# A change to a kernel

A Trainium2 kernel in raw Bass. Each change is traced through the code before it is run; then its result is given, and at the end why.

## The inputs

From the reference program:

~~~python
kernel_name = 'mk_decoder_postln_d2_seqx_r8_f2d658'
~~~

The reference program's inputs, by name, type and shape:

~~~text
x: float32 [4, 256, 256]
ctx_512: float32 [4, 256, 64]
L0_attn_slope_rate: float32 [16, 1, 1]
L0_attn_W_qkvu: float32 [1024, 256]
L0_attn_W_out: float32 [256, 256]
L0_xattn_W_k: float32 [64, 64]
L0_xattn_b_k: float32 [64]
L0_xattn_ln_gamma: float32 [256]
L0_xattn_ln_beta: float32 [256]
L0_ffn_W_router: float32 [256, 8]
L0_ffn_W_gate: float32 [256, 688]
L0_ffn_W_up: float32 [256, 688]
L0_ffn_W_down: float32 [688, 256]
L0_ffn_sA_gate: float32 [256, 8]
L0_ffn_sB_gate: float32 [8, 688]
L0_ffn_sA_up: float32 [256, 8]
L0_ffn_sB_up: float32 [8, 688]
L0_ffn_sA_down: float32 [688, 8]
L0_ffn_sB_down: float32 [8, 256]
L0_ffn_A_gate: float32 [8, 256, 8]
L0_ffn_B_gate: float32 [8, 8, 688]
L0_ffn_A_up: float32 [8, 256, 8]
L0_ffn_B_up: float32 [8, 8, 688]
L0_ffn_A_down: float32 [8, 688, 8]
L0_ffn_B_down: float32 [8, 8, 256]
L0_ffn_expert_bias: float32 [8]
L1_attn_w_norm: float32 [256]
L1_attn_W_in: float32 [256, 1024]
L1_attn_conv_w: float32 [4, 512]
L1_attn_conv_b: float32 [512]
L1_attn_W_xp: float32 [512, 160]
L1_attn_W_dt: float32 [128, 512]
L1_attn_b_dt: float32 [512]
L1_attn_A_log: float32 [512, 16]
L1_attn_D: float32 [512]
L1_attn_W_out: float32 [512, 256]
L1_ffn_router_w: float32 [16, 256]
L1_ffn_w_gate: float32 [16, 256, 176]
L1_ffn_w_up: float32 [16, 256, 176]
L1_ffn_w_down: float32 [16, 176, 256]
L1_ffn_sh_gate: float32 [256, 704]
L1_ffn_sh_up: float32 [256, 704]
L1_ffn_sh_down: float32 [704, 256]
L1_ffn_sh_gate_w: float32 [256, 1]
~~~

## The kernel

This version passes the check below. Parts that the changes do not touch are left out, as marked.

~~~python
from contextlib import ExitStack
import concourse.bass as bass
from concourse import mybir
F32 = mybir.dt.float32
BF16 = mybir.dt.bfloat16
ALU = mybir.AluOpType
ACT = mybir.ActivationFunctionType
AX_X = mybir.AxisListType.X
P = 128
B, S, D = 4, 256, 256
TT, KT = S // P, D // P
H0, HD0 = 16, 16
# ... lines 13 to 17 left out
DI, NS, DTR, NCONV = 512, 16, 128, 4
DT = DI // P
NK = NS // 2
NSTEP = 2 * NK
RING = 5
HQ, HKV, HD1 = 32, 8, 8
HG = HQ // HKV
E1, TOP1, IE, ISH = 16, 4, 176, 704
# ... lines 26 to 32 stand in the diff
V_WN, V_CW, V_CB, V_BDT, V_D, V_ALOG, V_BK, V_BCS, V_END = 0, 2, 18, 22, 26, 30, 94, 95, 96
R_GAMMA, R_BETA, R_BK, R_EB, R_SLOPE, R_END = 0, 256, 512, 576, 584, 600
PAIRS = [f"at{i}" for i in range(H0 // 2)]
FFN_G = [f"fg{m}" for m in range(MT0)]
STEPS = [f"s{n}" for n in range(NSTEP)]
BMAX = [f"bm{i}" for i in range(HQ // 2)]
BG = [f"bg{g}{c}" for g in range(HKV) for c in "ab"]
# ... lines 40 to 46 stand in the diff
         "s11": 1, "u2": 1}
AFTER_POOL = {"load": 4, "qkv": 4, "at0": 2, "at4": 5, "at7": 1, "ob": 10, "xb": 2, "fa2": 14, "fg2": 1, "fg5": 1,
              "fd2": 2, "fd3": 2, "m2": 2, "m4": 2, "d3": 2, "s2": 2, "s4": 3, "s5": 1, "s6": 1, "s7": 2, "s8": 1,
              "s9": 2, "s10": 2, "s12": 2, "s15": 1}
AFTER_PE = {"load": 2, "qkv": 1, "at1": 1, "at2": 2, "at3": 1, "at4": 2, "at5": 1, "at6": 1, "at7": 7, "oa": 2, "ob":
            4, "xa": 1, "xb": 1, "xc": 3, "xd": 5, "fa1": 2, "fa3": 1, "fg0": 1, "fg1": 1, "fg2": 2, "fg4": 1, "fg5":
            1, "fd1": 1, "fd2": 1, "fd3": 2, "m1": 1, "m2": 2, "m5": 1, "d1": 1, "d2": 2, "d3": 1, "d4": 1, "s3": 2,
            "s4": 1, "s5": 3, "s6": 1, "s7": 2, "s8": 1, "s9": 2, "s10": 1, "s11": 1, "s12": 1}
AFTER_DVE = {"load": 2, "at0": 1, "at1": 1, "at2": 1, "at3": 1, "at4": 2, "at5": 2, "at6": 1, "at7": 7, "oa": 2, "ob":
             1, "xa": 2, "xb": 4, "xc": 4, "xd": 1, "fa2": 1, "fa3": 4, "fg1": 3, "fg2": 1, "fd1": 2, "fd2": 2, "fd3":
# ... lines 57 to 63 stand in the diff
    for ph in FRONT:
        out += [("F", ph)] + [("B", next(back)) for _ in range(after.get(ph, 0))]
    return out
class Steps:
    def __init__(self, sem, known, ahead):
        self.sem, self.known, self.ahead = sem, known, ahead
        self.number, self.count, self.seen = {}, 0, 0
# ... lines 71 to 76 left out
        self.count = 0
    def step(self, name=None):
        self.count += 1
        if name is not None:
            self.number[name] = self.count
        return self.sem
    def at(self, name, b):
        number = self.known["number"][name] if self.known else 1
        return self.sem, b * self.total + (number + self.base)
    def last(self, b):
        return self.sem, b * self.total + (self.count + self.base)
    def end(self, b):
        return self.sem, b * self.total + (self.total + self.base)
def build(nc, ins, out, known):
    ctx = ExitStack()
    with ctx:
        def sb(name, shape, dt=F32):
            return ctx.enter_context(nc.sbuf_tensor(name, shape, dt))
# ... lines 95 to 113 left out
        m1 = KT * 2 * DI
        m2 = m1 + DT * (DTR + 2 * NS)
        m3 = m2 + DI
# ... lines 117 to 120 left out
        wr1 = sb("wr1", [P, KT, E1 + 1])
        mw = sb("mw", [P, MW_RING, 3 * D])
        ident = sb("ident", [P, P])
        ident_bf = sb("ident_bf", [P, P], BF16)
        pick = sb("pick", [P, 32], BF16)
        headmask = sb("headmask", [P, 8])
        ones = sb("ones", [P, 1])
        minus_half = sb("minus_half", [P, 4])
        idle_v, idle_g = sb("idle_v", [P, 1]), sb("idle_g", [P, 1])
        vec = sb("vec", [P, V_END])
        a_neg = sb("a_neg", [P, DT * NS])
# ... lines 132 to 138 stand in the diff
        kv = sb("kv", [P, TT, CD])
        vz = sb("vz", [P, TT, H0, 32])
        xp = sb("xp", [P, TT, D])
        xa = sb("xa", [P, TT, D])
        xb = sb("xb", [P, TT, D])
# ... lines 144 to 157 left out
        u2 = sb("u2", [P, DT, S])
        sres = sb("sres", [P, DT, S])
        delta = sb("delta", [P, DT, S])
        du = sb("du", [P, DT, S])
        bcp = sb("bcp", [P, S], BF16)
# ... lines 163 to 205 left out
        ao = q_t[:, :, :].rearrange("p h t -> p (h t)").bitcast(F32).rearrange("p (g t) -> p g t", g=HKV)
# ... lines 207 to 213 left out
        rsb = sb("rsb", [P, TT])
        smb = sb("smb", [P, 16])
        lg1 = sb("lg1", [P, TT, E1 + 1])
        pr1 = sb("pr1", [P, TT, E1 + 8])
# ... lines 218 to 232 stand in the diff
            return bank[:, :].rearrange("p (t n) -> p t n", t=2)
        def halfword(bank):
            return bank[:, :].bitcast(BF16)
        names = ["pe_front", "act_front", "dve_front", "pool_front", "pe_back", "act_back", "dve_back", "pool_back"]
        steps = {n: Steps(sem(n), known.get(n), n.endswith("back")) for n in names}
        pf, af, df, gf, pb, ab, db, gb = (steps[n] for n in names)
        consts_in = sem("consts_in")
        weights_in = sem("weights_in")
        l0_in, f_in = sem("l0_in"), sem("f_in")
        x_in = sem("x_in")
        c_in = sem("c_in")
        mw_in = [sem(f"mw_in{i}") for i in range(MW_RING)]
        nm_in = [sem(f"nm_in{i}") for i in range(2)]
        out_done = sem("out_done")
# ... lines 247 to 253 stand in the diff
        def run(eng, front, back, begin_f, begin_b, order):
            def fresh():
                for n in begin_f + begin_b:
                    n.begin()
            for ph in FRONT:
                front(0, ph)
            for b in range(1, B):
                fresh()
                for stream, ph in order:
                    (front if stream == "F" else back)(b if stream == "F" else b - 1, ph)
            fresh()
            for ph in BACK:
                back(B - 1, ph)
            fresh()
# ... lines 268 to 273 left out
            r = n % RING
            if r == 4:
                return hb5
            return hb[:, r, :, :]
        def rep_bank(k):
            return 2 if k in (0, 2) else 3
        def later(b):
            return b > 0
        @block.sync
        def _(sp):
            sp.dma_start(arena[:, 0:C_END], ins["consts"]).then_inc(consts_in, 16)
            sp.dma_start(rows[:, :], ins["rows"]).then_inc(consts_in, 16)
            sp.dma_start(vec[:, :], ins["vec"]).then_inc(consts_in, 16)
            sp.dma_start(wk[:, :], ins["wk"]).then_inc(consts_in, 16)
            def load(b):
                row = bass.ds(b, 1)
                sp.dma_start(w_l0, ins["w_l0"]).then_inc(l0_in, 16)
                sp.dma_start(x_tok[:, :, :], ins["x_tok"][row].rearrange("o p t n -> p (o t) n")).then_inc(x_in, 16)
                sp.dma_start(x_t[:, :, :], ins["x_t"][row].rearrange("o p t n -> p (o t) n")).then_inc(x_in, 16)
                sp.dma_start(ctx_t[:, :], ins["ctx_t"][row].rearrange("o p n -> (o p) n")).then_inc(x_in, 16)
            def front(b, ph):
                if ph == "ob":
                    sp.wait_ge(*pf.at("wo", b))
                    sp.dma_start(w_f, ins["w_f"]).then_inc(f_in, 16)
                    if later(b):
                        sp.wait_ge(*gf.at("k_split", b - 1))
                    sp.dma_start(c_tok[:, :, :], ins["c_tok"][bass.ds(b, 1)].rearrange("o p t n -> p (o t) n"))\
                        .then_inc(c_in, 16)
                if ph == "m5" and b < B - 1:
                    sp.wait_ge(*pf.at("down", b))
                    sp.wait_ge(*df.at("x_tok_read", b))
                    load(b + 1)
            def back(b, ph):
                if ph == "bq1":
                    sp.wait_ge(*pb.at(f"down{MT1 - 1}", b - 1))
                    for m in range(MW_RING):
                        sp.dma_start(mw[:, m, :], ins["w_moe"][m]).then_inc(mw_in[m], 16)
                if ph in BE and BE.index(ph) + MW_RING < MT1:
                    m = BE.index(ph)
                    sp.wait_ge(*pb.at(f"down{m}", b))
                    sp.dma_start(mw[:, m % MW_RING, :], ins["w_moe"][m + MW_RING])\
                        .then_inc(mw_in[m % MW_RING], 16)
                if ph == "bout":
                    sp.wait_ge(*db.at("y", b))
                    sp.dma_start(out[bass.ds(b, 1)].rearrange("o (t p) n -> p (o t) n", p=P), x5[:, :, :])\
                        .then_inc(out_done, 16)
            load(0)
# ... lines 321 to 327 stand in the diff
                for stream, ph in ORDER:
                    (front if stream == "F" else back)(b if stream == "F" else b - 1, ph)
            for stream, ph in ORDER:
                (front if stream == "F" else back)(B - 1 if stream == "F" else B - 2, ph)
            for ph in BACK:
                back(B - 1, ph)
            sp.wait_ge(out_done, 16 * B)
        @block.gpsimd
        def _(pool):
            g = nc.gpsimd
            g.memset(vz[:, :, :, :], 0.0).then_inc(init, 1)
            g.memset(ones[:, :], 1.0).then_inc(init, 1)
            g.memset(minus_half[:, :], -0.5).then_inc(init, 1)
            g.memset(bi0[:, :, :], NEG).then_inc(init, 1)
            g.memset(tr0[:, :, :], NEG).then_inc(init, 1)
# ... lines 343 to 356 stand in the diff
            def settle():
                g.tensor_tensor(idle_g[:, :], ones[:, :], ones[:, :], ALU.mult).then_inc(gf.step(), 1)
            def rsqrt(dst, src, wait, steps_, name):
                pool.wait_ge(*wait)
                g.tensor_tensor(dst, src, minus_half[:, 0:src.shape[-1]], ALU.pow).then_inc(steps_.step(name), 1)
            def scan_input(b, n):
# ... lines 363 to 367 left out
                if n == 0:
                    for i in range(2):
                        g.tensor_tensor(state(0)[:, i, :].rearrange("p (s t) -> p s t", s=2),
                                        du[:, i, :].unsqueeze(1).to_broadcast([P, 2, S]),
                                        b_rep[:, 0, :].rearrange("p (s t) -> p s t", s=2), ALU.mult)\
                            .then_inc(gf.step(f"dbu0_{i}"), 1)
# ... lines 374 to 376 left out
                g.tensor_tensor(state(n).rearrange("p d (s t) -> p d s t", s=2),
# ... lines 378 to 380 left out
                    .then_inc(gf.step(f"dbu{n}"), 1)
            def pair_sum(b, n):
                pool.wait_ge(*df.at(f"hc{n}", b))
                h = state(n)
                g.tensor_tensor(h[:, :, 0:S], h[:, :, 0:S], h[:, :, S:2 * S], ALU.add)\
                    .then_inc(gf.step(f"half{n}"), 1)
            def front(b, ph):
                if ph in PAIRS:
                    n = 2 * PAIRS.index(ph) + 1
                    h = head(n)
                    if n == 1 and not later(b):
                        pool.wait_ge(init_v, N_INIT_V)
# ... lines 393 to 406 left out
                if ph == "m2":
                    pool.wait_ge(c_in, b * 16 + 16)
                    pool.wait_ge(*pb.at("kt1", b - 1))
                    pool.wait_ge(*pb.at("av7", b - 1))
                    settle()
                    g.memset(q_sl[:, :, HW:], 0.0).then_inc(gf.step("zero_q"), 1)
                    g.tensor_copy(v32[:, :, :, 0:HD1], c_tok[:, :, :].rearrange("p t (g d) -> p t g d", d=HD1))\
                        .then_inc(gf.step("v32"), 1)
# ... lines 415 to 417 left out
                    g.tensor_scalar(krf, flat, float(HD1) ** -0.5, None, ALU.mult).then_inc(gf.step(), 1)
                    def slot(j):
                        return k_sl[:, :, :, 8 * j:8 * j + 8]
                    for part, slots in enumerate(((0, 2, 5), (1, 3), (4,))):
                        pool.wait_ge(*gf.last(b))
                        settle()
                        for j in slots:
                            ins_ = g.tensor_copy(slot(j), kr3.unsqueeze(2).to_broadcast([P, TT * HKV, 2, HD1]))
                            ins_.then_inc(gf.step("k_split" if part == 2 else None), 1)
                        if part < 2:
                            pool.wait_ge(*gf.last(b))
                            settle()
                            g.tensor_tensor(kr3, kr3, slot(slots[0])[:, :, 0, :], ALU.subtract).then_inc(gf.step(), 1)
# ... lines 431 to 439 left out
                if ph == "u2":
                    rsqrt(rs[:, :], ve[:, :], df.at("ve_ln4", b), gf, "rs_ln4")
            def back(b, ph):
                if ph == "ba2":
# ... lines 444 to 454 stand in the diff
            run(pool, front, back, [gf], [gb], ORDER_POOL)
        @block.scalar
        def _(act):
            a = nc.scalar
            act.wait_ge(consts_in, 64)
            a.activation(a_neg[:, :], vec[:, V_ALOG:V_ALOG + DT * NS], ACT.Exp).then_inc(init_a, 1)
            act.wait_ge(init_v, 4)
            for h in range(H0):
                a.activation(decay[:, h, :], arena[:, C_DIST:C_DIST + S], ACT.Exp,
                             scale=rows[:, R_SLOPE + h:R_SLOPE + h + 1]).then_inc(init_a, 1)
            def copy(dst, src, steps_, name, **kw):
                a.activation(dst, src, ACT.Copy, **kw).then_inc(steps_.step(name), 1)
            def front(b, ph):
                if ph == "qkv":
                    if not later(b):
                        act.wait_ge(init, 1)
# ... lines 471 to 473 left out
                    a.activation(th_a, F[1][:, :], ACT.Tanh, scale=0.5).then_inc(af.step("th_q"), 1)
                    act.wait_ge(*pf.at("k", b))
                    a.activation(th_b, F[2][:, :], ACT.Tanh, scale=0.5).then_inc(af.step("th_k"), 1)
# ... lines 477 to 516 left out
                if ph in FFN_G:
                    m = FFN_G.index(ph)
                    act.wait_ge(*pf.at(f"gu{m}", b))
                    if m >= 2:
                        act.wait_ge(*df.at(f"hid{m - 2}", b))
# ... lines 522 to 530 left out
                if ph == "m3":
                    for i in range(2):
                        act.wait_ge(*pf.at(f"xs{i}", b))
                        for d in (2 * i, 2 * i + 1):
                            w = V_CW + 4 * d + NCONV - 1
                            a.activation(acc[:, S * d:S * d + S], two(F[1 + i])[:, d % 2, :], ACT.Identity,
                                         scale=vec[:, w:w + 1], bias=vec[:, V_CB + d:V_CB + d + 1])\
                                .then_inc(af.step(f"tap{i}"), 1)
                if ph in ("m4", "m5"):
                    i = ("m4", "m5").index(ph)
                    act.wait_ge(*df.at(f"conv{i}", b))
                    half = slice(512 * i, 512 * i + 512)
                    a.activation(th_u[:, half], acc[:, half], ACT.Tanh, scale=0.5).then_inc(af.step(f"th_u{i}"), 1)
                if ph == "m5":
                    for i in range(2):
                        act.wait_ge(*pf.at(f"res{i}", b))
                        a.activation(th_c[:, 512 * i:512 * i + 512], F[3 - 3 * i][:, :], ACT.Tanh, scale=0.5)\
                            .then_inc(af.step(f"th_r{i}"), 1)
                if ph == "d1":
                    act.wait_ge(*pf.at("dtr", b))
                    copy(dtr[:, :], F[1][:, 0:S], af, "dtr", scale=0.5)
                    act.wait_ge(*pf.at("bct", b))
                    copy(bct[:, :], F[2][0:32, 0:S], af, "bct", scale=vec[0:32, V_BCS:V_BCS + 1])
                if ph == "d2":
                    for d in range(DT):
                        bank = F[3 - 3 * (d // 2)]
                        act.wait_ge(*pf.at(f"dl{d // 2}", b))
                        a.activation(delta[:, d, :], two(bank)[:, d % 2, :], ACT.Softplus,
                                     bias=vec[:, V_BDT + d:V_BDT + d + 1]).then_inc(af.step(f"delta{d // 2}"), 1)
                if ph == "d3":
                    replicate(b, 0)
                if ph == "d4":
                    act.wait_ge(*af.last(b))
                    for bank in F[0:2]:
                        a.activation(two(bank)[:, :, 0:1].rearrange("p t o -> p (t o)"), minus_half[:, 0:2], ACT.Copy,
                                     scale=0.0).then_inc(af.step(), 1)
# ... lines 567 to 575 left out
            def scan_decay(b, n):
                dp, k = divmod(n, NK)
                if k == 0:
                    act.wait_ge(*af.at(f"delta{dp}", b))
                for i in range(2):
                    if n >= 1:
                        act.wait_ge(*df.at(f"scan{n - 1}_{i}", b))
# ... lines 583 to 586 left out
                    ins_.then_inc(af.step(f"dA{n}_{i}"), 1)
# ... lines 588 to 590 left out
            def back(b, ph):
                if ph == "bq1":
                    act.wait_ge(*pb.at("kt0", b))
# ... lines 594 to 596 left out
                if ph == "bq2":
                    act.wait_ge(*gf.at("zero_q", b))
# ... lines 599 to 606 left out
                if ph == "bq3":
                    for i in (0, 2):
                        act.wait_ge(*pb.at(f"qt{i}", b))
                        copy(q_t[:, 4 * i:4 * i + 4, :].rearrange("p h t -> p (h t)"), halfword(K[i]), ab, f"qt{i}")
                if ph in ("bn0", "bn1"):
                    i = ("bn0", "bn1").index(ph)
                    act.wait_ge(*pb.at(f"nm{i}", b))
                    copy(nm_t[:, i, :], halfword(K[2])[0:HQ // 2, 0:S], ab, f"nm{i}")
                    act.wait_ge(*ab.last(b))
# ... lines 616 to 618 left out
                if ph in BG:
                    gi, half = divmod(BG.index(ph), 2)
                    for j in (2 * half, 2 * half + 1):
                        m = 4 * gi + j
                        act.wait_ge(*pb.at(f"sT{m}", b))
                        if gi >= 1:
                            act.wait_ge(*pb.at(f"av{gi - 1}" if half else f"avh{gi - 1}", b))
                        a.activation(probs[:, m % 4, :], K[m % 2][:, :], ACT.Exp).then_inc(ab.step(f"p{m}"), 1)
                if ph == "br1":
                    act.wait_ge(*pb.at("x5t", b))
# ... lines 629 to 635 stand in the diff
                                     accum_out=smb[:, 2 + t:3 + t]).then_inc(ab.step(f"pr{t}"), 1)
# ... lines 637 to 657 stand in the diff
            t_ = nc.tensor
            def mm(dst, lhsT, rhs, start, stop):
                return t_.matmul(dst, lhsT, rhs, start=start, stop=stop, skip_group_check=True)
            def spin(bank, count):
                for _ in range(count):
                    mm(bank[:, 0:S], ident[:, :], rows[:, 0:S], True, True)
            def turn(bank, src, steps_, name):
                for k in range(KT):
                    for t in range(TT):
                        last = t_.transpose(bank[:, k * S + t * P:k * S + t * P + P], src[:, t, k * P:k * P + P],
                                            ident[:, :])
                last.then_inc(steps_.step(name), 1)
            def project(bank, w, cols, src, steps_, name):
                for i, c in enumerate(cols):
                    for k in range(KT):
                        last = mm(bank[:, i * S:i * S + S], w[:, k, c:c + P], src[:, k, :], k == 0, k == KT - 1)
# ... lines 674 to 690 left out
            def replicate(b, k):
                if k == 0:
                    pe.wait_ge(*df.at("bcp", b))
# ... lines 694 to 715 left out
            def sum_states(b, n):
# ... lines 717 to 721 left out
                if n < NSTEP - 1:
                    pe.wait_ge(*(gf.at(f"half{n}", b) if in_halves(n) else df.at(f"hc{n}", b)))
                parts = 1 if in_halves(n) else 2
                for i in range(2):
                    if n == NSTEP - 1:
                        pe.wait_ge(*df.at(f"hc{n}_{i}", b))
                    for s in range(parts):
                        last = mm(F[3][:, i * S:i * S + S], ident[:, :], state(n)[:, i, s * S:s * S + S],
                                  k == 0 and i == 0 and s == 0, k == NK - 1 and s == parts - 1)
                last.then_inc(pf.step(f"y{n}"), 1)
            def scan_out(b, i):
                for d in (2 * i, 2 * i + 1):
                    pe.wait_ge(*df.at(f"yz{i}_{d % 2}", b))
                    for t in range(TT):
                        last = mm(F[0][:, t * D:t * D + D], yz[:, d, t * P:t * P + P], wmo[:, d, :],
                                  d == 0 and t == 0, d == DT - 1)
                return last
            def front(b, ph):
                if not later(b):
                    spin(K[0], IDLE_FIRST.get(ph, 0))
                if ph == "qkv":
                    if not later(b):
                        pe.wait_ge(consts_in, 64)
                    else:
                        pe.wait_ge(*df.at("yz1_1", b - 1))
                    pe.wait_ge(x_in, b * 48 + 48)
                    pe.wait_ge(l0_in, b * 16 + 16)
                    project(F[1], wqkvu, (0, P), x_t, pf, "q")
                    project(F[2], wqkvu, (D, D + P), x_t, pf, "k")
                    project(F[3], wqkvu, (3 * D, 3 * D + P), x_t, pf, "u")
                    if later(b):
# ... lines 753 to 758 left out
                if ph in PAIRS:
                    i = PAIRS.index(ph)
                    for n in (2 * i, 2 * i + 1):
# ... lines 762 to 769 left out
                        bank = F[n % 3]
# ... lines 771 to 776 left out
                    if i % 2 == 0 and i:
                        q = i // 2
                        pe.wait_ge(*df.at(f"a{4 * q - 2}", b))
                        pe.wait_ge(*gf.at(f"a{4 * q - 1}", b))
                        linear_av(b, q - 1)
                if ph == "oa":
                    if not later(b):
                        pe.wait_ge(init_v, N_INIT_V)
                        pe.wait_ge(init, N_INIT)
                    pe.wait_ge(*df.at("a14", b))
                    pe.wait_ge(*gf.at("a15", b))
# ... lines 788 to 791 left out
                    mm(F[1][0:CD, 0:S], wk[:, :], ctx_t[:, :], True, True).then_inc(pf.step("kv_t"), 1)
# ... lines 793 to 810 left out
                if ph == "xb":
                    pe.wait_ge(*af.at("x1t", b))
                    for t in range(TT):
                        last = mm(F[3][0:CD, 0:S], kv[:, t, :], xt[:, t, :], t == 0, t == TT - 1)
                    last.then_inc(pf.step("o_t"), 1)
                if ph == "xc":
                    pe.wait_ge(*af.at("o_t", b))
                    for t in range(TT):
                        last = mm(F[1][:, t * S:t * S + S], o_t[:, t * P:t * P + P], kv_t[:, :], True, True)
# ... lines 820 to 826 stand in the diff
                if ph == "fa2":
                    pe.wait_ge(*af.at("x2t", b))
                    for t in range(TT):
                        for k in range(KT):
                            last = mm(two(F[1])[:, t, 0:FA], xt[:, k, t * P:t * P + P], wrouter0[:, k, :],
# ... lines 832 to 842 left out
                if ph in FFN_G:
# ... lines 844 to 849 left out
                    last.then_inc(pf.step(f"gu{m}"), 1)
                    if m >= 1:
                        pe.wait_ge(*df.at(f"hid{m - 1}", b))
# ... lines 853 to 855 left out
                if ph == "fd1":
                    pe.wait_ge(*df.at(f"hid{MT0 - 1}", b))
                    down0(MT0 - 1).then_inc(pf.step("down"), 1)
# ... lines 859 to 915 left out
            def attend(b, g, t):
                if t == 0 and g >= 2:
                    pe.wait_ge(*db.at(f"ao{g - 2}", b))
                for j in range(4):
                    i, v = divmod(j, 2)
                    m = 4 * g + 2 * t + v
                    pe.wait_ge(*ab.at(f"p{m}", b))
                    last = t_.matmul(K[2 + g % 2][32 * j:32 * j + 32, 0:S], v32[:, t, g, :],
                                     probs[:, m % 4, i * S:i * S + S], start=(t == 0), stop=(t == TT - 1),
                                     skip_group_check=True)
                last.then_inc(pb.step(f"av{g}" if t == TT - 1 else f"avh{g}"), 1)
# ... lines 927 to 933 stand in the diff
            def back(b, ph):
                if b == B - 1:
                    spin(F[1], IDLE_LAST.get(ph, 0))
                if ph in ("bq1", "bq3"):
                    if ph == "bq1":
                        pe.wait_ge(*db.end(b - 1))
                        pe.wait_ge(*gf.at("k_split", b))
                    else:
                        pe.wait_ge(*db.at("qsl", b))
                        pe.wait_ge(*ab.at("ql", b))
                    name, src, banks = ("kt", k_tok, 2) if ph == "bq1" else ("qt", q_tr, 4)
                    for i in range(banks):
                        hw = halfword(K[i])
# ... lines 947 to 950 left out
                        last.then_inc(pb.step(f"{name}{i}"), 1)
                if ph in ("bn0", "bn1"):
# ... lines 953 to 956 left out
                    last.then_inc(pb.step(f"nm{i}"), 1)
                if ph in BMAX:
                    n = BMAX.index(ph)
                    g, s = divmod(n, 2)
                    if n == 9:
                        pe.wait_ge(*ab.at("nm0", b))
                    if n == 0:
                        pe.wait_ge(*ab.at("qt2", b))
# ... lines 965 to 970 left out
                    last.then_inc(pb.step(f"ms{n}"), 1)
                if ph in BG:
                    g, t = divmod(BG.index(ph), 2)
                    if t == 0 and g == 0:
                        pe.wait_ge(*db.at(f"mx{len(BMAX) - 2}", b))
                    if t == 1 and g == 0:
                        pe.wait_ge(*ab.at("nm1", b))
                    if t == 0 and g % 4 == 0:
                        pe.wait_ge(nm_in[g // 4], b * 32 + 32)
                    for v in range(2):
                        m = 4 * g + 2 * t + v
                        if m >= 2:
                            pe.wait_ge(*ab.at(f"p{m - 2}", b))
                        mm(K[m % 2][:, :], k_t[:, g, v, t * P:t * P + P],
                           q_t[:, 2 * g:2 * g + 2, :].rearrange("p h t -> p (h t)"), True, True)\
                            .then_inc(pb.step(f"sT{m}"), 1)
# ... lines 987 to 992 left out
                if ph == "ba2":
                    for i in range(4):
                        s, half = divmod(i, 2)
                        if i == 0:
                            pe.wait_ge(*db.at("ao7", b))
                        for g in range(4):
                            last = t_.transpose(K[i][:, g * P:g * P + P], ao[:, 4 * half + g, s * P:s * P + P],
                                                ident[:, :])
                        last.then_inc(pb.step(f"ot{i}"), 1)
                if ph == "br1":
                    pe.wait_ge(*db.at("x5", b))
                    turn(K[0], x5, pb, "x5t")
                if ph == "br2":
# ... lines 1006 to 1043 stand in the diff
            v = nc.vector
            dve.wait_ge(consts_in, 64)
            v.tensor_copy(ident[:, :], arena[:, C_IDENT:C_IDENT + P]).then_inc(init_v, 1)
            v.tensor_copy(ident_bf[:, :], arena[:, C_IDENT:C_IDENT + P]).then_inc(init_v, 1)
            v.tensor_scalar(headmask[:, :], arena[:, C_HEADMASK:C_HEADMASK + 8], 0.25, None, ALU.mult)\
                .then_inc(init_v, 1)
            v.tensor_scalar(rows[:, R_SLOPE:R_END], rows[:, R_SLOPE:R_END], -1.0, None, ALU.mult).then_inc(init_v, 1)
            v.tensor_copy(pick[:, :], arena[:, C_PARTID:C_PARTID + 32])
            v.tensor_scalar(d_half[:, :], vec[:, V_D:V_D + DT], 0.5, None, ALU.mult).then_inc(init_v, 1)
            dve.wait_ge(init_a, N_INIT_A)
# ... lines 1054 to 1057 left out
            dve.wait_ge(init_v, N_INIT_V)
            def own(steps_, b):
                dve.wait_ge(*steps_.last(b))
            def settle():
                v.memset(idle_v[:, :], 0.0)
            def moments(b, src, steps_, st, mvt):
                own(steps_, b)
                for t in range(TT):
                    v.bn_stats(st[:, t, :], src[:, t, :]).then_inc(steps_.step(), 1)
# ... lines 1067 to 1093 left out
            def front(b, ph):
# ... lines 1095 to 1193 left out
                if ph in FFN_G:
                    m = FFN_G.index(ph)
                    bank = F[3 * (m % 2)]
# ... lines 1197 to 1252 left out
                    v.tensor_copy(bcp[64:96, :], bcr[:, :]).then_inc(df.step("bcp"), 1)
# ... lines 1254 to 1292 left out
            def conv_silu(b, i):
                dve.wait_ge(*af.at(f"th_u{i}", b))
                half = slice(512 * i, 512 * i + 512)
# ... lines 1296 to 1307 left out
            def back(b, ph):
# ... lines 1309 to 1346 left out
                if ph == "ba2":
                    for i in range(4):
                        s, half = divmod(i, 2)
                        dve.wait_ge(*pb.at(f"ot{i}", b))
# ... lines 1351 to 1358 left out
                    v.tensor_tensor(xqf, xqf, x4f, ALU.add).then_inc(db.step("x4_read"), 1)
# ... lines 1360 to 1363 left out
                if ph == "br2":
                    dve.wait_ge(*ab.at("lg1", b))
                    v.tensor_reduce(smb[:, 0:2], lg1[:, :, 0:E1], AX_X, ALU.max, negate=True)\
                        .then_inc(db.step("nm1"), 1)
                    dve.wait_ge(*ab.at("tsg", b))
                    v.reciprocal(smb[:, 6:8], smb[:, 2:4]).then_inc(db.step(), 1)
# ... lines 1370 to 1376 left out
                    top(pr1, v81, tr1, rp1, TOP1, E1, db, b)
                    v.scalar_tensor_tensor(cb[:, :, 0:E1], rp1[:, :, 0:E1], 2 * NEG, pr1[:, :, 0:E1], ALU.is_equal,
                                           ALU.mult).then_inc(db.step(), 1)
                    own(db, b)
                    v.tensor_reduce(smb[:, 8:10], cb[:, :, 0:E1], AX_X, ALU.add).then_inc(db.step(), 1)
                    own(db, b)
                    v.tensor_scalar(smb[:, 10:12], smb[:, 8:10], 1e-9, None, ALU.max).then_inc(db.step(), 1)
                    own(db, b)
# ... lines 1385 to 1410 stand in the diff
                    v.tensor_tensor(xqf, K[3][:, :], x5f, ALU.add).then_inc(db.step(), 1)
                    layernorm(b, xq, x5, db, gb, "ln6", st6b, mvb, veb, rsb)
                    db.number["y"] = db.count
            run(dve, front, back, [df], [db], ORDER_DVE)
    return {n: {"total": s.seen, "number": s.number} for n, s in steps.items()}
def kernel(**inputs):
    import numpy as np
# ... lines 1418 to 1440 left out
        np.eye(P, dtype=f), np.maximum(m - p, 0).astype(f), (m >= p).astype(f),
# ... lines 1442 to 1449 left out
    arrays = {
# ... lines 1451 to 1464 left out
                     lora_b(i["L0_ffn_B_down"], i["L0_ffn_sB_down"])),
        "w_m": flat(tiles(i["L1_attn_W_in"]), tiles(i["L1_attn_W_xp"]), i["L1_attn_W_dt"],
                    tiles(i["L1_attn_W_out"])),
        "wr1": tiles(np.concatenate([i["L1_ffn_router_w"].T, i["L1_ffn_sh_gate_w"]], 1)),
# ... lines 1469 to 1485 stand in the diff
    arrays["c_tok"] = c.reshape(B, TT, P, CD).transpose(0, 2, 1, 3)
    arrays["ctx_t"] = c.transpose(0, 2, 1)
    arrays = {k: np.ascontiguousarray(v) for k, v in arrays.items()}
    def program(known):
        nc = bacc.Bacc("TRN2", target_bir_lowering=False, num_devices=1)
        ins = {k: nc.dram_tensor("in_" + k, v.shape, mybir.dt.from_np(v.dtype), kind="ExternalInput").ap()
               for k, v in arrays.items()}
        out = nc.dram_tensor("y", (B, S, D), F32, kind="ExternalOutput").ap()
        return nc, build(nc, ins, out, known)
    _, known = program({})
    nc, _ = program(known)
    r = run_bass_kernel_spmd(nc, [{"in_" + k: v for k, v in arrays.items()}], core_ids=[0])
    return r.results[0]["y"]
~~~

## The check

Each version is built for the chip and then run in the instruction-level simulator with its race detector on. The run must end, and the outputs must be finite and agree with the reference within bounds. A version can fail by a data race, a semaphore race, a deadlock, NaN or inf, wrong values, a read of memory that it has not written, or a refusal by the build. The simulator fills memory that was never written with NaN and refuses most reads of bytes that still belong to an earlier tile.

## Change 1, to the kernel above

~~~diff
--- before.py
+++ after.py
@@ -26,7 +26,8 @@
 MTE = E1 * IE // P
 MTS = -(-ISH // P)
 MT1 = MTE + MTS
-MW_RING = 5
+MW_RING = 6
+HID_RING = 4
 NEG = -1e30
 HW = 48
 C_IDENT, C_DIST, C_CAUSAL, C_HEADMASK, C_PARTID, C_END = 0, 128, 384, 640, 648, 680
@@ -40,7 +41,7 @@
 BE = [f"be{m}" for m in range(MT1)]
 FRONT = (["load", "qkv"] + PAIRS + ["oa", "ob", "xa", "xb", "xc", "xd", "fa1", "fa2", "fa3"] + FFN_G +
          ["fd1", "fd2", "fd3", "m1", "m2", "m3", "m4", "m5", "d1", "d2", "d3", "d4"] + STEPS + ["u1", "u2"])
-BACK = ["bq1", "bq2", "bq3"] + BMAX[:9] + ["bn0"] + BMAX[9:] + BG[:1] + ["bn1"] + BG[1:] + ["ba1", "ba2", "br1", "br2", "br3"] + BE + ["bout"]
+BACK = ["bq1", "bq2", "bq3"] + BMAX[:9] + ["bn0"] + BMAX[9:] + BG[:1] + ["bn1"] + BG[1:] + ["ba1", "ba2", "br1", "br2"] + BE[:3] + ["br3"] + BE[3:] + ["bout"]
 AFTER = {"load": 2, "qkv": 2, "at0": 4, "at2": 1, "at4": 1, "at5": 3, "at6": 3, "ob": 8, "xa": 1, "xb": 3, "xc": 1,
          "xd": 6, "fa2": 1, "fa3": 2, "fg0": 1, "fg2": 2, "fg5": 1, "fd1": 2, "fd2": 2, "fd3": 2, "m2": 2, "m5": 1,
          "d1": 2, "d2": 1, "s1": 1, "s2": 1, "s3": 2, "s4": 1, "s5": 3, "s6": 2, "s7": 1, "s8": 1, "s9": 2, "s10": 1,
@@ -57,7 +58,7 @@
              2, "m2": 1, "m3": 2, "d2": 3, "d4": 1, "s2": 2, "s3": 1, "s4": 2, "s5": 3, "s6": 1, "s7": 2, "s8": 1,
              "s9": 2, "s10": 1, "s11": 1, "s15": 1}
 IDLE_FIRST = {"xa": 7, "fa1": 19}
-IDLE_LAST = {"bq3": 11, "bn0": 4, "br1": 9, "br3": 10}
+IDLE_LAST = {"bq3": 11, "bn0": 4, "br1": 9}
 def merged(after):
     assert sum(after.values()) == len(BACK)
     back, out = iter(BACK), []
@@ -132,7 +133,6 @@
         d_half = sb("d_half", [P, DT])
         rows = sb("rows", [P, R_END])
         decay = sb("decay", [P, H0, S])
-        expand = sb("expand", [P, MT1 * P], BF16)
         x_tok = sb("x_tok", [P, TT, D])
         x_t = sb("x_t", [P, KT, S])
         ctx_t = sb("ctx_t", [CD, S])
@@ -218,15 +218,13 @@
         rp1 = sb("rp1", [P, TT, E1 + 8])
         v81 = sb("v81", [P, TT, 8])
         tr1 = sb("tr1", [P, TT, 8])
-        cb = sb("cb", [P, TT, 32])
-        cbr = sb("cbr", [P, TT, 32])
-        cp = sb("cp", [P, TT, 96], BF16)
-        c_t = sb("c_t", [P, S], BF16)
-        crs = ao[:, 0:4, :].rearrange("p (r m) n -> p r m n", r=2)
-        thg, hraw = ao[:, 4:6, :], ao[:, 6:8, :]
-        spare = sb("spare", [P, (KT + 3) * S])
+        cb = sb("cb", [P, TT, E1 + 1])
+        cbx = sb("cbx", [P, TT, P])
+        crs = ao[:, 0:2, :]
+        thg, hraw = ao[:, 2:5, :], ao[:, 5:8, :]
+        spare = sb("spare", [P, (KT + HID_RING) * S])
         x5t = spare[:, 0:KT * S].rearrange("p (k t) -> p k t", k=KT)
-        hid1 = spare[:, KT * S:(KT + 3) * S].rearrange("p (r t) -> p r t", r=3)
+        hid1 = spare[:, KT * S:].rearrange("p (r t) -> p r t", r=HID_RING)
         F = [ctx.enter_context(nc.psum_tensor(f"F{i}", [P, 512], F32)) for i in range(4)]
         K = [ctx.enter_context(nc.psum_tensor(f"B{i}", [P, 512], F32)) for i in range(4)]
         def two(bank):
@@ -247,7 +245,7 @@
         init = sem("init")
         init_v = sem("init_v")
         init_a = sem("init_a")
-        N_INIT, N_INIT_V, N_INIT_A = 15, 6, 17
+        N_INIT, N_INIT_V, N_INIT_A = 13, 6, 17
         ORDER, ORDER_POOL = merged(AFTER), merged(AFTER_POOL)
         ORDER_PE, ORDER_DVE = merged(AFTER_PE), merged(AFTER_DVE)
         block = ctx.enter_context(nc.Block())
@@ -321,7 +319,6 @@
             sp.dma_start(w_lb[:, :], ins["w_lb"]).then_inc(weights_in, 16)
             sp.dma_start(w_m[:, :], ins["w_m"]).then_inc(weights_in, 16)
             sp.dma_start(wr1[:, :, :], ins["wr1"]).then_inc(weights_in, 16)
-            sp.dma_start(expand[:, :].bitcast(mybir.dt.int32), ins["expand"]).then_inc(weights_in, 16)
             for ph in FRONT:
                 front(0, ph)
             for b in range(1, B - 1):
@@ -343,14 +340,12 @@
             g.memset(pr1[:, :, :], -1.0).then_inc(init, 1)
             g.memset(tr1[:, :, :], -1.0).then_inc(init, 1)
             g.memset(w9[:, :, :], 1.0 / RANK).then_inc(init, 1)
-            g.memset(cb[:, :, :], 0.0).then_inc(init, 1)
             g.memset(v32[:, :, :, :], 0.0).then_inc(init, 1)
             g.memset(k_tok[:, :, :, :], 1.0).then_inc(init, 1)
             g.memset(k_t[:, :, :, :], 0.0).then_inc(init, 1)
-            pool.wait_ge(init, 12)
+            pool.wait_ge(init, 11)
             g.memset(v32[:, :, :, HD1:HD1 + 1], 1.0).then_inc(init, 1)
-            for t in (bcp, c_t):
-                g.memset(t[:, :], 0.0).then_inc(init, 1)
+            g.memset(bcp[:, :], 0.0).then_inc(init, 1)
             pool.wait_ge(init, N_INIT)
             for i, s_ in enumerate((pb, gb, db, ab)):
                 g.memset(x4[:, 0, i:i + 1], 0.0).then_inc(s_.sem, s_.total)
@@ -444,11 +439,12 @@
                     rsqrt(rsb[:, :], veb[:, :], db.at("ve_ln5", b), gb, "rs_ln5")
                 if ph in BE:
                     m = BE.index(ph)
-                    pool.wait_ge(*ab.at(f"cr{m // 2}", b))
+                    if m == 0:
+                        pool.wait_ge(*ab.at("crs", b))
                     pool.wait_ge(*db.at(f"gu{m}", b))
-                    if m >= 3:
-                        pool.wait_ge(*pb.at(f"down{m - 3}", b))
-                    g.tensor_tensor(hid1[:, m % 3, :], hraw[:, m % 2, :], crs[:, (m // 2) % 2, m % 2, :], ALU.mult)\
+                    if m >= HID_RING:
+                        pool.wait_ge(*pb.at(f"down{m - HID_RING}", b))
+                    g.tensor_tensor(hid1[:, m % HID_RING, :], hraw[:, m % 3, :], crs[:, int(m >= MTE), :], ALU.mult)\
                         .then_inc(gb.step(f"hid{m}"), 1)
                 if ph == "bout":
                     rsqrt(rsb[:, :], veb[:, :], db.at("ve_ln6", b), gb, "rs_ln6")
@@ -629,7 +625,7 @@
                     copy(x5t[:, :, :], two(K[0]), ab, "x5t")
                 if ph == "br2":
                     act.wait_ge(*pb.at("lg", b))
-                    copy(lg1[:, :, :], two(K[1])[:, :, 0:E1 + 1], ab, "lg1")
+                    copy(lg1[:, :, :], two(K[3])[:, :, 0:E1 + 1], ab, "lg1")
                     act.wait_ge(*db.at("nm1", b))
                     for t in range(TT):
                         a.activation(pr1[:, t, 0:E1], lg1[:, t, 0:E1], ACT.Exp, bias=smb[:, t:t + 1],
@@ -637,21 +633,15 @@
                     a.activation(smb[:, 4:6], lg1[:, :, E1:E1 + 1].rearrange("p t o -> p (t o)"), ACT.Tanh, scale=0.5)\
                         .then_inc(ab.step("tsg"), 1)
                 if ph == "br3":
-                    act.wait_ge(*pb.at("c_t", b))
-                    copy(c_t[0:96, :], halfword(K[2])[0:96, 0:S], ab, "c_t")
+                    act.wait_ge(*pb.at("route", b))
+                    copy(crs.rearrange("p m n -> p (m n)"), K[3][:, :], ab, "crs", scale=0.5)
                 if ph in BE:
                     m = BE.index(ph)
-                    p = m // 2
                     act.wait_ge(*pb.at(f"gu{m}", b))
-                    if m >= 2:
-                        act.wait_ge(*db.at(f"gu{m - 2}", b))
-                    a.activation(thg[:, m % 2, :], K[m % 2][:, 0:S], ACT.Tanh, scale=0.5)\
+                    if m >= 3:
+                        act.wait_ge(*db.at(f"gu{m - 3}", b))
+                    a.activation(thg[:, m % 3, :], K[m % 3][:, 0:S], ACT.Tanh, scale=0.5)\
                         .then_inc(ab.step(f"th{m}"), 1)
-                    if m % 2 == 0:
-                        act.wait_ge(*pb.at(f"cr{p}", b))
-                        if p >= 2:
-                            act.wait_ge(*gb.at(f"hid{2 * p - 3}", b))
-                        copy(crs[:, p % 2, :, :], two(K[2]), ab, f"cr{p}")
             run(act, front, back, [af], [ab], ORDER)
         @block.tensor
         def _(pe):
@@ -820,7 +810,7 @@
                     last.then_inc(pf.step("sim"), 1)
                 if ph == "fa1":
                     if not later(b):
-                        pe.wait_ge(weights_in, 64)
+                        pe.wait_ge(weights_in, 48)
                     pe.wait_ge(f_in, b * 16 + 16)
                     pe.wait_ge(*df.at("x2", b))
                     turn(F[0], xb, pf, "x2t")
@@ -927,7 +917,7 @@
             def expert_down(b, m):
                 pe.wait_ge(*gb.at(f"hid{m}", b))
                 for t in range(TT):
-                    last = mm(K[3][:, t * D:t * D + D], hid1[:, m % 3, t * P:t * P + P],
+                    last = mm(K[3][:, t * D:t * D + D], hid1[:, m % HID_RING, t * P:t * P + P],
                               mw[:, m % MW_RING, 2 * D:3 * D],
                               m == 0 and t == 0, m == MT1 - 1)
                 last.then_inc(pb.step(f"down{m}"), 1)
@@ -1006,38 +996,33 @@
                     pe.wait_ge(*ab.at("x5t", b))
                     for t in range(TT):
                         for k in range(KT):
-                            last = mm(two(K[1])[:, t, 0:E1 + 1], x5t[:, k, t * P:t * P + P], wr1[:, k, :],
+                            last = mm(two(K[3])[:, t, 0:E1 + 1], x5t[:, k, t * P:t * P + P], wr1[:, k, :],
                                       k == 0, k == KT - 1)
                     last.then_inc(pb.step("lg"), 1)
                 if ph == "br3":
-                    pe.wait_ge(*db.at("cp", b))
-                    hw = halfword(K[2])
-                    for t in range(TT):
-                        last = t_.transpose(hw[0:96, t * P:t * P + P], cp[:, t, :], ident_bf[:, :])
-                    last.then_inc(pb.step("c_t"), 1)
+                    for t in range(TT):
+                        pe.wait_ge(*db.at(f"cb{t}", b))
+                        mm(K[3][:, t * P:t * P + P], cbx[:, t, :], ident[:, :], True, True)
+                        last = mm(K[3][:, S + t * P:S + t * P + P], cb[:, t, E1:E1 + 1].to_broadcast([P, P]),
+                                  ident[:, :], True, True)
+                    last.then_inc(pb.step("route"), 1)
                 if ph in BE:
                     m = BE.index(ph)
-                    p, slot = m // 2, m % MW_RING
+                    slot = m % MW_RING
                     pe.wait_ge(mw_in[slot], b * (len(range(slot, MT1, MW_RING)) * 16) + (m // MW_RING) * 16 + 16)
-                    if m >= 2:
-                        pe.wait_ge(*db.at(f"gu{m - 2}", b))
+                    if m >= 3:
+                        pe.wait_ge(*db.at(f"gu{m - 3}", b))
                     for u in range(2):
                         for k in range(KT):
                             c = u * D + k * P
-                            last = mm(K[m % 2][:, u * S:u * S + S], mw[:, slot, c:c + P], x5t[:, k, :],
+                            last = mm(K[m % 3][:, u * S:u * S + S], mw[:, slot, c:c + P], x5t[:, k, :],
                                       k == 0, k == KT - 1)
                     last.then_inc(pb.step(f"gu{m}"), 1)
-                    if m % 2 == 0:
-                        pe.wait_ge(*ab.at("c_t" if p == 0 else f"cr{p - 1}", b))
-                        for i in range(2):
-                            c = (m + i) * P
-                            last = mm(K[2][:, i * S:i * S + S], expand[:, c:c + P], c_t[:, :], True, True)
-                        last.then_inc(pb.step(f"cr{p}"), 1)
-                    if m >= 2:
-                        expert_down(b, m - 2)
+                    if m >= 3:
+                        expert_down(b, m - 3)
                 if ph == "bout":
-                    expert_down(b, MT1 - 2)
-                    expert_down(b, MT1 - 1)
+                    for m in range(MT1 - 3, MT1):
+                        expert_down(b, m)
             run(pe, front, back, [pf], [pb], ORDER_PE)
         @block.vector
         def _(dve):
@@ -1385,26 +1370,18 @@
                     v.reciprocal(smb[:, 12:14], smb[:, 10:12]).then_inc(db.step(), 1)
                     own(db, b)
                     for t in range(TT):
-                        v.tensor_scalar(cb[:, t, 0:E1], cb[:, t, 0:E1], smb[:, 12 + t:13 + t], None, ALU.mult)\
-                            .then_inc(db.step(), 1)
-                    src = cb
-                    for k in range(3):
-                        own(db, b)
-                        part = cp[:, :, 32 * k:32 * k + 32]
-                        v.tensor_copy(part, src[:, :, :]).then_inc(db.step("cp"), 1)
-                        if k < 2:
-                            own(db, b)
-                            v.tensor_tensor(cbr[:, :, :], src[:, :, :], part, ALU.subtract).then_inc(db.step(), 1)
-                            src = cbr
+                        v.tensor_scalar(cbx[:, t, :].rearrange("p (e r) -> p e r", e=E1),
+                                        cb[:, t, 0:E1].unsqueeze(2).to_broadcast([P, E1, P // E1]),
+                                        smb[:, 12 + t:13 + t], None, ALU.mult).then_inc(db.step(f"cb{t}"), 1)
                 if ph in BE:
                     m = BE.index(ph)
                     dve.wait_ge(*ab.at(f"th{m}", b))
-                    v.scalar_tensor_tensor(thg[:, m % 2, :], thg[:, m % 2, :], 1.0, K[m % 2][:, 0:S], ALU.add,
+                    v.scalar_tensor_tensor(thg[:, m % 3, :], thg[:, m % 3, :], 1.0, K[m % 3][:, 0:S], ALU.add,
                                            ALU.mult).then_inc(db.step(), 1)
-                    if m >= 2:
-                        dve.wait_ge(*gb.at(f"hid{m - 2}", b))
+                    if m >= 3:
+                        dve.wait_ge(*gb.at(f"hid{m - 3}", b))
                     own(db, b)
-                    v.tensor_tensor(hraw[:, m % 2, :], thg[:, m % 2, :], K[m % 2][:, S:2 * S], ALU.mult)\
+                    v.tensor_tensor(hraw[:, m % 3, :], thg[:, m % 3, :], K[m % 3][:, S:2 * S], ALU.mult)\
                         .then_inc(db.step(f"gu{m}"), 1)
                 if ph == "bout":
                     dve.wait_ge(*pb.at(f"down{MT1 - 1}", b))
@@ -1469,17 +1446,14 @@
     }
     def units(experts, shared):
         w = np.zeros((D, MT1 * P), f)
-        w[:, :E1 * IE] = experts.transpose(1, 0, 2).reshape(D, -1)
+        w[:, :E1 * IE] = experts.reshape(E1, D, MTE, P // E1).transpose(1, 2, 0, 3).reshape(D, -1)
         w[:, E1 * IE:E1 * IE + ISH] = shared
         return w.reshape(KT, P, MT1, P).transpose(2, 1, 0, 3).reshape(MT1, P, -1)
     down = np.zeros((MT1 * P, D), f)
-    down[:E1 * IE] = i["L1_ffn_w_down"].reshape(-1, D)
+    down[:E1 * IE] = i["L1_ffn_w_down"].reshape(E1, MTE, P // E1, D).transpose(1, 0, 2, 3).reshape(-1, D)
     down[E1 * IE:E1 * IE + ISH] = i["L1_ffn_sh_down"]
     arrays["w_moe"] = np.concatenate([units(i["L1_ffn_w_gate"], i["L1_ffn_sh_gate"]),
                                       units(i["L1_ffn_w_up"], i["L1_ffn_sh_up"]), down.reshape(MT1, P, D)], axis=2)
-    unit = np.minimum(np.arange(MT1 * P) // IE, E1)
-    half = np.where((p < 96) & (p % 32 == unit[None, :]), 0x3F00, 0).astype(np.uint16)
-    arrays["expand"] = half.view(np.int32)
     x, c = i["x"], i["ctx_512"]
     arrays["x_tok"] = x.reshape(B, TT, P, D).transpose(0, 2, 1, 3)
     arrays["x_t"] = x.transpose(0, 2, 1).reshape(B, KT, P, S).transpose(0, 2, 1, 3)
~~~

### Trace

1. The diff, in order:
- `MW_RING` 5→6 and `HID_RING = 4`: `mw`, `mw_in`, `hid1`.
- `BACK`: be0..be2 move ahead of br3. `IDLE_LAST` loses br3.
- `expand`, `cbr`, `cp`, `c_t` go. `cb` narrows to 17 columns and `cbx` appears. `crs`, `thg`, `hraw` are recut in `ao`; `spare` grows.
- `N_INIT` 15→13, `init` wait 12→11, `weights_in` 64→48.
- Pool: `hid` waits on `crs` once, rings 4/3.
- ACT: `lg1` and `crs` from K[3]; `thg` by m % 3.
- PE: lg and route into K[3], gu into K[m % 3], downs three behind.
- DVE: writes `cbx`; gate and up rings of 3.
- Host: expert columns permuted, `expand` removed.

2. Counts. The `init` memsets are vz, ones, minus_half, bi0, tr0, pr1, tr1, w9 (8), then v32, k_tok, k_t = 11. The v32 ones column and bcp make 13. `weights_in`: w_lb, w_m, wr1 = 48. Both constants agree.

3. Space per partition: mw +3072 B, spare +1024, cbx +1024, cb −120, cbr −256, cp −384, c_t −512, expand −7168. The total shrinks by 3320 B.

4. Does the weight permutation match the routing rows? MTE = 16·176/128 = 22, MTS = 6, MT1 = 28. `reshape(E1, D, MTE, 8).transpose(1,2,0,3)` puts unit 8m+r of expert e at tile m, row 8e+r; the down weights use (MTE, E1, 8, D), the same order. `cbx[p,t,8e+r]` = cb[p,t,e]·reciprocal, and `cbx.T @ ident` puts row 8e+r on partition 8e+r for all tokens. Each of the 22 tiles therefore shares one table. Shared tiles m ≥ 22 take crs[:,1,:], the transpose of the broadcast column E1. The old bf16 0x3F00 was 0.5; the copy now has `scale=0.5`. Values agree.

5. Who writes `cb[:, :, E1]` now that the memset is gone? The old `expand` chose column 16 for the shared unit, so the shared gate had to be there. Its writer lies in left-out lines 1370–1376, which the diff leaves alone; 17 columns include index 16. Columns 17..31 were read only by the removed copies and subtracts. That writer stands before several `own(db, b)` waits, hence before `cb0`, which PE awaits.

6. Operands. `tensor_scalar` reads SBUF [P,16,8] with step 0 and a [P,1] pointer, output 128 fp32: legal. The route matmuls read fp32 SBUF, a stationary step of 0 included, and write 128 columns of K[3]. Each starts and stops alone. The Trainium skill's PSUM page says a first matmul clears bits and not data, so four such matmuls in one bank keep each other's values.

7. Bank K[3]. Users in order from ba2 on: ot3 (read by DVE in ba2), lg, route, downs. PE br2 waits `x5t`, which follows DVE's x5, so ot3 has been read. Route waits `cb0`, which follows `nm1`, which follows ACT's `lg1` copy. Down0 waits `hid0`; Pool be0 waits `crs`, ACT's read of the whole bank. Down0 starts with t = 0, clearing the bank; t = 1 has start False and overwrites cleared columns. DVE reads in bout after down27. No overlap remains.

8. Banks K[0..2]. gu0 overwrites x5t in K[0]: br2 already waited on ACT's copy. gu1 and gu2 meet ot1 and ot2, consumed before x5. gu3 waits db gu0, the last reader of K[0], and that op followed th0. A middle trip, m = 13: K[1], waits gu10, then down10. Last, m = 27: K[0], waits gu24, down24; bout issues 25, 26, 27.

9. SBUF rings. thg slot m%3: ACT waits gu{m−3}. hraw slot m%3: DVE waits hid{m−3}. hid1 slot m%4: Pool waits down{m−4}; at m = 27, down23, issued in be26. crs, thg and hraw cover ao 0:2, 2:5, 5:8, disjoint. Their first writes follow gu0 or route, issued after the ot transposes whose results fed x5. For the next batch, PE bq1 waits `db.end(b-1)`, after down27 and thus after all hids, before q_t is refilled.

10. mw ring. Slot s is loaded at bq1 and again after down{m}. For slot 3 the units are 3, 9, 15, 21, 27: five loads, 80 per batch; unit 27 waits 64+16 = 80. One load per semaphore is in flight, since down{m} follows the wait for load m. PE be9 needs unit 9, sent after down3, which be6 issued. SP stands before m5 waiting down7, issued in PE be10; nothing there needs batch b+1's load. No cycle.

11. Does the new order deadlock? Positions in BACK (71 phases): be0 = 42, be1 = 43, be2 = 44, br3 = 45, be3 = 46 as before. Pool reaches 42 after fa2 and blocks on `crs`. ACT has br3 after fd2; PE has br3 after fd2; DVE has br2 after fg2. So Pool's front work from fa3 on must not be needed by ACT or PE through fd2.

12. Testing that. The passing Pool already sat after fa2 in ba2 waiting `ve_ln5`, which DVE gives after fg1. It also sat in old be1, after fg5, waiting gu1, which DVE gave after fd2. So DVE through fd2 needs no Pool work after fg5. Printed fg bodies wait only on PE, DVE and ACT. Remaining are front bodies in left-out lines, PE's and ACT's in fd2 among them; no printed line shows a Pool wait there.

13. The other loops at this place. PE be0..be2 wait only on mw. ACT th0..th2 need only gu. DVE be0, be1 stand after fd1; ACT's stand after fg5 and fd1. DVE br2 precedes be0, so `cb0`, `cb1` come without br3. DVE be3 needs hid0, hence crs, whose producers do not wait on DVE be3. For the last batch, BACK runs alone: PE be0, be1, be2, route; ACT th0..2, crs; Pool hid0; PE down0 in be3. It closes.

14. Weighing. The riskiest new access is down0's clear of K[3] against ACT's crs copy, closed by Pool's `ab.at("crs", b)` and PE's `gb.at("hid0")`. The remaining doubt is Pool's earlier stop in the merged order, where fd2 bodies are left out. The forecast is that the version passes.

Verdict before the run: it passes the check (chance of passing: 85 in 100).

### Result

The version passed the check. It also gave the right result on a Trainium2 chip.

## Why change 1 passed

A near version failed with a data race:

~~~text
PsumBankConflict: PSUM bank conflict (core 0): Activation READ(B1) and the earlier PE WRITE(B1) both use PSUM bank 5, partitions 0-31, and nothing orders them: the earlier instruction is PE instruction #2544 and engine Activation is only synchronized with PE instructions through #2536.
Prior Instruction I-4555 :  PE Matmult out=[dt.float32@B1_set+256:[[512, 128], [1, 256]]] in=[dt.float32@spare_set+256:[[1536, 128], [1, 256]], dt.float32@mw_set+1152:[[4608, 128], [1, 128]]] start_tensor_calc=False stop_tensor_calc=True tile_size=(128, 128) tile_position=(0, 0)  update:S[pe_back]++1
[cut]
~~~

From that version to this one (the hunks that bear on the fault; 12 others are left out):

~~~diff
--- before.py
+++ after.py
@@ -623,5 +626,5 @@
                 if ph == "br2":
                     act.wait_ge(*pb.at("lg", b))
-                    copy(lg1[:, :, :], two(K[1])[:, :, 0:E1 + 1], ab, "lg1")
+                    copy(lg1[:, :, :], two(K[3])[:, :, 0:E1 + 1], ab, "lg1")
                     act.wait_ge(*db.at("nm1", b))
                     for t in range(TT):
@@ -987,5 +997,5 @@
                     for t in range(TT):
                         for k in range(KT):
-                            last = mm(two(K[1])[:, t, 0:E1 + 1], x5t[:, k, t * P:t * P + P], wr1[:, k, :],
+                            last = mm(two(K[3])[:, t, 0:E1 + 1], x5t[:, k, t * P:t * P + P], wr1[:, k, :],
                                       k == 0, k == KT - 1)
                     last.then_inc(pb.step("lg"), 1)
~~~

The easiest break is the bank that takes the router logits. `BE[:3]` now runs before `br3`, so on PE `be0` and `be1` follow `br2` with no `br3` wait between. In be1, `if m >= 3:` skips the bank wait and the matmuls go into `K[m % 3]`, K[1]. No PE wait there covers ACT's `lg1` copy.

This version puts the logits in `two(K[3])`, in both the matmul and the copy. The next PE write to that bank is the route, behind `pe.wait_ge(*db.at(f"cb{t}", b))`. DVE issues cb0 only after waiting for `lg1`. Down0 then waits for hid0, and Pool waited for `crs` before that.

The near version used `two(K[1])` in both places. The message's PE write is B1+256 from spare+256 and mw_set+1152. 1152 = 768 + 256 + 128, meaning slot 1, u = 1, k = 1: the last matmul of gu1. ACT was synchronised through #2536, and the write is #2544. Where `BACK` runs alone, for the last batch, the four matmuls each of gu0 and gu1 fill that gap (in a merged trip PE front phases stand between), so #2536 is likely the last logits matmul and the read the `lg1` copy.

The rule comes from the message, and the Trainium skill's PSUM page has it too: two engines on one bank and quadrant need an order, even at disjoint columns. By that page, unordered overlap can raise a collision on the chip and spoil reads (near version on a chip: not run).

The trace in hindsight. Step 7 decided it, by ordering lg, route and downs in K[3]. Step 8 supplied the other half: gu1 in K[1] meets only ot1, already consumed. Neither step said that logits left in K[1] would race with gu1, which is what the near run shows.

Recounted: −3320 B of space, 13 and 11 for `init`, 48 for `weights_in`, 71 phases with be0 at 42 and br3 at 45, and unit 27 at 80.

Step 5 rested on left-out lines for the writer of column E1. Step 12 rested on left-out front bodies for Pool's earlier stop. The pass settles both for this program: the shared gate arrives and the merged orders close. Steps 7 and 8 also took ot's readers from left-out lines.

To carry over. When phases are moved ahead of a phase whose wait held them back, and their first trips skip the ring wait, list the last reader of each PSUM bank they write and find the wait that orders it, even where the columns differ.
